# A change to a kernel

A Trainium2 kernel in Tile for eight cores. Each change is traced through the code before it is run; then its result is given, and at the end why.

## The inputs

From the reference program:

~~~python
kernel_name = 'mk_seq_postln_d1_jaxref_r8_d2a7df'
_drawn_inputs = setup_float32
def setup_float32(seed: int=0):
    np.random.seed(seed)
    _w = jnp.asarray
    def _L0_attn_setup():
        import jax, jax.numpy as jnp
        import numpy as np
        B, N, DIM = (2, 256, 128)
        H = 16
        HD = DIM // H
        key = jax.random.key(0)
        ks = jax.random.split(key, 4)
        x = jax.random.normal(ks[0], (B, N, DIM), dtype=jnp.float32)
        w_qkv = jax.random.normal(ks[1], (DIM, 3 * DIM), dtype=jnp.float32) / np.sqrt(DIM)
        w_proj = jax.random.normal(ks[2], (DIM, DIM), dtype=jnp.float32) / np.sqrt(DIM)
        b_proj = jax.random.normal(ks[3], (DIM,), dtype=jnp.float32) * 0.01
        return {'x': x, 'w_qkv': w_qkv, 'w_proj': w_proj, 'b_proj': b_proj}
    _L0_attn_in = _L0_attn_setup()
    def _L0_ffn_setup():
        import jax, jax.numpy as jnp
        import numpy as np
        D_MODEL = 128
        H_SHARED = 256
        H_ROUTED = 128
        N_EXPERTS = 8
        TOP_K = 2
        key = jax.random.key(0)
        ks = jax.random.split(key, 8)
        B, T = (2, 256)
        sc_d = 1.0 / np.sqrt(D_MODEL)
        sc_hs = 1.0 / np.sqrt(H_SHARED)
        sc_hr = 1.0 / np.sqrt(H_ROUTED)
        return {'x': jax.random.normal(ks[0], (B, T, D_MODEL), dtype=jnp.float32), 'router_w': jax.random.normal(ks[1], (N_EXPERTS, D_MODEL), dtype=jnp.float32) * sc_d, 'router_bias': jnp.zeros((N_EXPERTS,), dtype=jnp.float32), 'sw1': jax.random.normal(ks[2], (D_MODEL, H_SHARED), dtype=jnp.float32) * sc_d, 'sw3': jax.random.normal(ks[3], (D_MODEL, H_SHARED), dtype=jnp.float32) * sc_d, 'sw2': jax.random.normal(ks[4], (H_SHARED, D_MODEL), dtype=jnp.float32) * sc_hs, 'ew1': jax.random.normal(ks[5], (N_EXPERTS, D_MODEL, H_ROUTED), dtype=jnp.float32) * sc_d, 'ew2': jax.random.normal(ks[6], (N_EXPERTS, H_ROUTED, D_MODEL), dtype=jnp.float32) * sc_hr}
    _L0_ffn_in = _L0_ffn_setup()
    _d = {'L0_attn_x': _L0_attn_in['x'], 'L0_attn_w_qkv': _L0_attn_in['w_qkv'], 'L0_attn_w_proj': _L0_attn_in['w_proj'], 'L0_attn_b_proj': _L0_attn_in['b_proj'], 'L0_ffn_router_w': _L0_ffn_in['router_w'], 'L0_ffn_router_bias': _L0_ffn_in['router_bias'], 'L0_ffn_sw1': _L0_ffn_in['sw1'], 'L0_ffn_sw3': _L0_ffn_in['sw3'], 'L0_ffn_sw2': _L0_ffn_in['sw2'], 'L0_ffn_ew1': _L0_ffn_in['ew1'], 'L0_ffn_ew2': _L0_ffn_in['ew2']}
    _x0 = _d['L0_attn_x']
    _d['L0_attn_x'] = jax.random.normal(jax.random.fold_in(jax.random.key(0), 1), (8, 1024, 128), dtype=_x0.dtype)
    del _x0
    return _d
def setup_float32(seed=0):
    import zlib
    import numpy as np
    out = dict(_drawn_inputs(seed))
    spreads = {'L0_ffn_router_bias': (0.0, 0.1)}
    factors = {}
    for name, (base, spread) in spreads.items():
        noise = np.random.default_rng([zlib.crc32(name.encode()), seed]).standard_normal(out[name].shape)
        drawn = base * np.exp(spread * noise) if base else spread * noise
        out[name] = jnp.asarray(drawn.astype(out[name].dtype))
    for name, factor in factors.items():
        out[name] = (out[name] * factor).astype(out[name].dtype)
    return out
def setup_inputs():
    return {k: jnp.asarray(v).astype(jnp.bfloat16) for k, v in setup_float32(0).items()}
~~~

## The kernel

This version passes the check below.

~~~python
import concourse.tile as tile
from concourse import bass, mybir
from concourse.masks import make_identity
from concourse.kernels.custom_comms.mesh import tile_mesh_allgather_device
BF = mybir.dt.bfloat16
F32 = mybir.dt.float32
I32 = mybir.dt.int32
I16 = mybir.dt.int16
ACTF = mybir.ActivationFunctionType
OP = mybir.AluOpType
ET = mybir.EngineType
NT = 1024
H = 16
HD = 8
D_ = 128
E = 8
LOG2E = 1.4426950408889634
LN2 = 0.6931471805599453
QS = (HD ** -0.5) * LOG2E * 128.0
ESC = LN2 / 128.0
PA = 0.33203125
PB = 0.66796875
STEP = 1.335
INF = 1.0e9
BLOCKS = [(0, 4), (4, 2), (6, 2)]
def input_shard_spec():
    return {"L0_attn_x": (("core_a", "core_b", "hbm"), None, None)}
def kernel(tc, ins, outs):
    nc = tc.nc
    out = outs[0]
    x = ins["L0_attn_x"]
    with (
        tc.sbuf_pool(name="const", bufs=1) as cp,
        tc.sbuf_pool(name="pp", bufs=8) as pp,
        tc.sbuf_pool(name="dp", bufs=6) as dp,
        tc.sbuf_pool(name="work", bufs=2) as wp,
        tc.psum_pool(name="psd", bufs=1) as psd,
        tc.psum_pool(name="pav", bufs=1) as pav,
        tc.tile_pool(name="dr", bufs=2, space=bass.MemoryType.DRAM) as dr,
        tc.manual_schedule(engines={ET.PE, ET.Activation, ET.DVE}),
    ):
        X = cp.tile([128, 8, D_], BF, name="X")
        xr = x[0].rearrange("(p t) c -> p t c", t=8)
        W = cp.tile([128, 384], BF, name="W")
        nc.sync.dma_start(out=X[:, 0:4, :], in_=xr[:, 0:4, :])
        nc.scalar.dma_start(out=W[:], in_=ins["L0_attn_w_qkv"][:, :])
        nc.sync.dma_start(out=X[:, 4:8, :], in_=xr[:, 4:8, :])
        rw8 = cp.tile([8, 128], BF, name="rw8")
        nc.sync.dma_start(out=rw8[:], in_=ins["L0_ffn_router_w"][:, :])
        rbias = cp.tile([128, 8], BF, name="rbias")
        nc.sync.dma_start(out=rbias[:], in_=ins["L0_ffn_router_bias"][:].unsqueeze(0).to_broadcast([128, 8]))
        bproj = cp.tile([1, D_], BF, name="bproj")
        nc.sync.dma_start(out=bproj[:], in_=ins["L0_attn_b_proj"][:].unsqueeze(0))
        Wp = cp.tile([128, D_], BF, name="Wp")
        nc.sync.dma_start(out=Wp[:], in_=ins["L0_attn_w_proj"][:, :])
        sw1 = cp.tile([128, 256], BF, name="sw1")
        nc.sync.dma_start(out=sw1[:], in_=ins["L0_ffn_sw1"][:, :])
        sw3 = cp.tile([128, 256], BF, name="sw3")
        nc.sync.dma_start(out=sw3[:], in_=ins["L0_ffn_sw3"][:, :])
        sw2 = cp.tile([128, 2, D_], BF, name="sw2")
        nc.sync.dma_start(out=sw2[:], in_=ins["L0_ffn_sw2"].rearrange("(k p) d -> p k d", p=128))
        ew1 = cp.tile([128, E, 128], BF, name="ew1")
        nc.sync.dma_start(out=ew1[:], in_=ins["L0_ffn_ew1"].rearrange("e d h -> d e h"))
        ew2 = cp.tile([128, E, D_], BF, name="ew2")
        nc.sync.dma_start(out=ew2[:], in_=ins["L0_ffn_ew2"].rearrange("e h d -> h e d"))
        ident = cp.tile([128, 128], BF, name="ident")
        make_identity(nc, ident[:])
        identf = cp.tile([128, 128], F32, name="identf")
        make_identity(nc, identf[:])
        ones1 = cp.tile([1, 128], BF, name="ones1")
        nc.vector.memset(ones1[:], 1.0)
        mhalf = cp.tile([128, 4], F32, name="mhalf")
        nc.vector.memset(mhalf[:], -0.5)
        Va = cp.tile([128, 8, H, 32], BF, name="Va")
        nc.vector.memset(Va[:], 1.0)
        VA = cp.tile([128, 8, H, 32], BF, name="VA")
        VB = cp.tile([128, 8, H, 32], BF, name="VB")
        nc.gpsimd.memset(VA[:], PA)
        nc.gpsimd.memset(VB[:], PB)
        xT = cp.tile([128, 8, 128], BF, name="xT")
        xTf = xT[:].rearrange("c t p -> c (t p)")
        QT = cp.tile([128, 4, NT], BF, name="QT")
        Qd = cp.tile([128, NT], BF, name="Qd")
        KT = cp.tile([128, NT], BF, name="KT")
        hsel = cp.tile([128, 4], F32, name="hsel")
        nc.vector.tensor_reduce(
            out=hsel[:], in_=identf[:].rearrange("p (g j d) -> p j g d", g=4, j=4), axis=mybir.AxisListType.XY, op=OP.add)
        qsel = cp.tile([128, 1], F32, name="qsel")
        nc.vector.tensor_scalar(out=qsel[:], in0=hsel[:, 0:1], scalar1=QS, scalar2=None, op0=OP.mult)
        def xpose(hf, pool, tag):
            xps = pool.tile([128, 4, 128], BF, name="xps", tag=tag)
            for t in range(4):
                nc.tensor.transpose(xps[:, t, :], X[:, hf * 4 + t, :], ident[:])
            return xps
        def proj_qk(p, qk, half):
            nc.tensor.matmul(p, lhsT=W[:, qk * 128:qk * 128 + 128], rhs=xTf[:, half * 512:half * 512 + 512], start=True, stop=True)
        def misc_k1():
            p = psd.tile([128, 512], F32, name="k1", tag="d")
            proj_qk(p[:], 1, 1)
            nc.vector.tensor_copy(out=KT[:, 512:1024], in_=p[:])
        def mask_q(half, j0):
            c = slice(half * 512, half * 512 + 512)
            for j in range(j0, 4):
                nc.gpsimd.tensor_scalar(out=QT[:, j, c], in0=Qd[:, c], scalar1=hsel[:, j:j + 1], scalar2=1.0, op0=OP.mult, op1=OP.mult)
        def misc_q1():
            p = psd.tile([128, 512], F32, name="q1", tag="d")
            proj_qk(p[:], 0, 1)
            nc.vector.tensor_scalar(out=Qd[:, 512:1024], in0=p[:], scalar1=QS, scalar2=None, op0=OP.mult)
            mask_q(1, 0)
        def misc_v1():
            vps = psd.tile([128, 4, 128], F32, name="vps", tag="d")
            for t in range(4):
                nc.tensor.matmul(vps[:, t, :], lhsT=xT[:, 4 + t, :], rhs=W[:, 256:384], start=True, stop=True)
            evac_v(1, vps)
        def evac_v(hf, vps):
            k = slice(hf * 4, hf * 4 + 4)
            nc.vector.tensor_copy(out=Va[:, k, :, 0:8], in_=vps[:].rearrange("p t (h d) -> p t h d", h=H))
            nc.gpsimd.tensor_scalar(out=VA[:, k, :, 0:8], in0=Va[:, k, :, 0:8], scalar1=PA, scalar2=1.0, op0=OP.mult, op1=OP.mult)
            nc.gpsimd.tensor_scalar(out=VB[:, k, :, 0:8], in0=Va[:, k, :, 0:8], scalar1=PB, scalar2=1.0, op0=OP.mult, op1=OP.mult)
        def misc_rw():
            rwp = psd.tile([128, 8], BF, name="rwp", tag="d")
            nc.tensor.transpose(rwp[:], rw8[:], ident[0:8, 0:8])
            nc.vector.tensor_copy(out=rwT[:], in_=rwp[:])
            nc.vector.tensor_copy(out=rbf[:], in_=rbias[:])
        O = cp.tile([128, 8, H, HD], BF, name="O")
        def ln_stats(y, n):
            st = wp.tile([128, n, 6], F32, name="ln_st")
            mv = wp.tile([128, n, 2], F32, name="ln_mv")
            rs = wp.tile([128, n], F32, name="ln_rs")
            for t in range(n):
                nc.vector.bn_stats(out=st[:, t, :], in_=y[:, t, :])
            for t in range(n):
                nc.vector.bn_aggr(out=mv[:, t, :], in_=st[:, t, :])
            ve = wp.tile([128, n], F32, name="ln_ve")
            nc.gpsimd.tensor_scalar(out=ve[:], in0=mv[:, :, 1], scalar1=1.0, scalar2=1e-5, op0=OP.mult, op1=OP.add)
            nc.gpsimd.tensor_tensor(out=rs[:], in0=ve[:], in1=mhalf[:, 0:n], op=OP.pow)
            return mv, rs
        def ln_apply(dst, y, n, mr):
            mv, rs = mr
            for t in range(n):
                nc.vector.tensor_scalar(
                    out=dst[:, t, :], in0=y[:, t, :], scalar1=mv[:, t, 0:1], scalar2=rs[:, t:t + 1],
                    op0=OP.subtract, op1=OP.mult,
                )
        clock = [0]
        dve_t = [0.0]
        def D(c, after=0.0):
            dve_t[0] = max(dve_t[0], after, clock[0] * STEP + 0.3) + c
            return dve_t[0]
        def PEnow():
            return (clock[0] + 1) * STEP + 0.6
        banks = [(psd, "d")]
        rot = [0]
        gp = []
        def newbank(shape, dt, name):
            rot[0] += 1
            pool, tag = banks[rot[0] % len(banks)]
            return pool.tile(shape, dt, name=name, tag=tag)
        inject = []
        def ffn(t0, T, tail):
            N = T * 128
            ts = lambda i: bass.ts(i, 128)
            sx, sb = str(T), f"_{t0}"
            bank = newbank
            atp = bank([128, T, 128], BF, "atp")
            for t in range(T):
                nc.tensor.transpose(atp[:, t, :], O[:, t0 + t, :, :].rearrange("p h d -> p (h d)"), ident[:])
            aT = wp.tile([128, T, 128], BF, name="aT" + sx)
            nc.vector.tensor_copy(out=aT[:], in_=atp[:])
            e = D(0.06 + 0.07 * T, PEnow())
            yield e, e + 0.2, True
            yp = bank([128, T, D_], F32, "yp")
            for t in range(T):
                nc.tensor.matmul(yp[:, t, :], lhsT=ident[:], rhs=X[:, t0 + t, :], start=True, stop=False)
                nc.tensor.matmul(yp[:, t, :], lhsT=ones1[:], rhs=bproj[:], start=False, stop=False)
                nc.tensor.matmul(yp[:, t, :], lhsT=aT[:, t, :], rhs=Wp[:], start=False, stop=True)
            y1 = wp.tile([128, T, D_], F32, name="y1" + sx, bufs=1)
            mr = ln_stats(yp, T)
            e = D(0.28 * T, PEnow() + 0.2 * T)
            yield INF, e + 0.55 + 0.17 * T, False
            ln_apply(y1, yp, T, mr)
            e = D(0.32 * T)
            yield e, e + 0.1, True
            ytp = bank([128, T, 128], F32, "ytp")
            for t in range(T):
                nc.tensor.transpose(ytp[:, t, :], y1[:, t, :], identf[:])
            yT = wp.tile([128, N], BF, name="yT" + sb, bufs=1)
            yL = wp.tile([128, T, 128], BF, name="yL" + sx, bufs=1)
            yT3 = yT[:].rearrange("d (t p) -> d t p", t=T)
            if tail:
                nc.scalar.copy(yT[:], ytp[:].rearrange("d t p -> d (t p)"))
                nc.vector.tensor_tensor(out=yL[:], in0=ytp[:], in1=yT3, op=OP.subtract)
                yield
            else:
                yTf = wp.tile([128, T, 128], F32, name="yTf" + sx, bufs=1)
                nc.vector.tensor_copy(out=yTf[:], in_=ytp[:])
                nc.gpsimd.tensor_copy(out=yT[:], in_=yTf[:].rearrange("d t p -> d (t p)"))
                nc.gpsimd.tensor_tensor(out=yL[:], in0=yTf[:], in1=yT3, op=OP.subtract)
                e = D(0.06 + 0.14 * T, PEnow())
                yield e, e + 0.3 + 0.55 * T, True
            rp = bank([128, T, E], F32, "rp")
            for t in range(T):
                nc.tensor.matmul(rp[:, t, :], lhsT=yT[:, ts(t)], rhs=rwT[:], start=True, stop=False)
                nc.tensor.matmul(rp[:, t, :], lhsT=yL[:, t, :], rhs=rwT[:], start=False, stop=True)
            if tail:
                aps = [bank([128, N], F32, "ap_") for _ in range(2)]
                for k in range(2):
                    nc.tensor.matmul(aps[k][:], lhsT=sw1[:, ts(k)], rhs=yT[:], start=True, stop=True)
            else:
                yield INF, PEnow() - 0.7, False
            th = wp.tile([128, T, E], F32, name="th" + sx)
            nc.scalar.activation(out=th[:], in_=rp[:], func=ACTF.Tanh, scale=0.5)
            if tail:
                tas = []
                for k in range(2):
                    ta = wp.tile([128, N], F32, name="tat" + sx)
                    nc.scalar.activation(out=ta[:], in_=aps[k][:], func=ACTF.Tanh, scale=0.5)
                    tas.append(ta)
            s = wp.tile([128, T, E], F32, name="s" + sx)
            nc.vector.tensor_scalar(out=s[:], in0=th[:], scalar1=0.5, scalar2=0.5, op0=OP.mult, op1=OP.add)
            sel = wp.tile([128, T, E], F32, name="sel" + sx)
            nc.vector.tensor_tensor(out=sel[:], in0=s[:], in1=rbf[:].unsqueeze(1).to_broadcast([128, T, E]), op=OP.add)
            top = wp.tile([128, T, 8], F32, name="top" + sx)
            for t in range(T):
                nc.vector.max(out=top[:, t, :], in_=sel[:, t, :])
            SH = wp.tile([128, 2, N], BF, name="SH" + sb, bufs=1)
            us = []
            def sh1(k, ap_, ta):
                u = wp.tile([128, N], F32, name="u" + sx)
                nc.vector.scalar_tensor_tensor(out=u[:], in0=ta[:], scalar=1.0, in1=ap_[:], op0=OP.add, op1=OP.mult)
                us.append(u)
            def sh2(k):
                bp = bank([128, N], F32, "bp")
                nc.tensor.matmul(bp[:], lhsT=sw3[:, ts(k)], rhs=yT[:], start=True, stop=True)
                nc.vector.scalar_tensor_tensor(out=SH[:, k, :], in0=us[k][:], scalar=0.5, in1=bp[:], op0=OP.mult, op1=OP.mult)
            if tail:
                sh1(0, aps[0], tas[0])
            nc.vector.memset(top[:, :, 2:8], -3.0e38)
            rep = wp.tile([128, T, E], F32, name="rep" + sx)
            for t in range(T):
                nc.vector.match_replace(out=rep[:, t, :], in_to_replace=top[:, t, :], in_values=sel[:, t, :], imm_value=-3.3e38)
            if tail:
                sh1(1, aps[1], tas[1])
            mask = wp.tile([128, T, E], F32, name="mask" + sx)
            nc.vector.tensor_tensor(out=mask[:], in0=rep[:], in1=sel[:], op=OP.not_equal)
            gs = wp.tile([128, T, E], F32, name="gs" + sx)
            nc.vector.tensor_tensor(out=gs[:], in0=mask[:], in1=s[:], op=OP.mult)
            den = wp.tile([128, T], F32, name="den" + sx)
            nc.vector.tensor_reduce(out=den[:], in_=gs[:], axis=mybir.AxisListType.X, op=OP.add)
            if tail:
                sh2(0)
            de = wp.tile([128, T], F32, name="de" + sx)
            nc.vector.tensor_scalar(out=de[:], in0=den[:], scalar1=1e-9, scalar2=None, op0=OP.add)
            hh = wp.tile([128, T], F32, name="hh" + sx)
            nc.vector.tensor_scalar(out=hh[:], in0=den[:], scalar1=1e-9, scalar2=0.5, op0=OP.is_le, op1=OP.mult)
            rc = wp.tile([128, T], F32, name="rc" + sx)
            nc.vector.reciprocal(out=rc[:], in_=de[:])
            if tail:
                sh2(1)
            rg = wp.tile([128, T], F32, name="rg" + sx)
            nc.vector.scalar_tensor_tensor(out=rg[:], in0=den[:], scalar=1e-9, in1=rc[:], op0=OP.is_gt, op1=OP.mult)
            c1 = wp.tile([128, T, E], F32, name="c1" + sx)
            for t in range(T):
                nc.vector.tensor_scalar(out=c1[:, t, :], in0=s[:, t, :], scalar1=rg[:, t:t + 1], scalar2=hh[:, t:t + 1], op0=OP.mult, op1=OP.add)
            comb = wp.tile([128, T, E], BF, name="comb" + sb)
            nc.vector.tensor_tensor(out=comb[:], in0=c1[:], in1=mask[:], op=OP.mult)
            G = wp.tile([128, E, N], BF, name="G" + sb, bufs=1)
            GC = wp.tile([128, E, N], BF, name="GC" + sb, bufs=1)
            def gelu_mm(e0, n, pool):
                hp = pool.tile([128, n, N], F32, name="hp" + sx, tag="s")
                for i in range(n):
                    nc.tensor.matmul(hp[:, i, :], lhsT=ew1[:, e0 + i, :], rhs=yT[:], start=True, stop=True)
                return hp
            def gelu_act(e0, n, hp):
                nc.scalar.activation(out=G[:, e0:e0 + n, :], in_=hp[:], func=ACTF.Gelu)
            if tail:
                per = 1024 // N
                for e0 in range(0, E, per):
                    gelu_act(e0, per, gelu_mm(e0, per, gp[0]))
                yield
                pe = 4 // T
                for e0 in range(0, E, pe):
                    cb = bank([128, pe, T, 128], F32, "cb")
                    for q in range(pe):
                        for t in range(T):
                            nc.tensor.matmul(cb[:, q, t, :], lhsT=comb[:, t, e0 + q:e0 + q + 1].to_broadcast([128, 128]), rhs=ident[:], start=True, stop=True)
                    nc.vector.tensor_tensor(
                        out=GC[:, e0:e0 + pe, :], in0=G[:, e0:e0 + pe, :], in1=cb[:].rearrange("m q t p -> m q (t p)"), op=OP.mult)
            else:
                e = D(2.6 + 0.25 * T, PEnow() - 0.4)
                yield clock[0] * STEP + 1.0, PEnow(), True
                for k in range(2):
                    ap_ = bank([128, N], F32, "ap_")
                    nc.tensor.matmul(ap_[:], lhsT=sw1[:, ts(k)], rhs=yT[:], start=True, stop=True)
                    yield INF, PEnow() - 0.7, False
                    ta = wp.tile([128, N], F32, name="ta" + sx, bufs=1)
                    nc.scalar.activation(out=ta[:], in_=ap_[:], func=ACTF.Tanh, scale=0.5)
                    sh1(k, ap_, ta)
                    e = D(0.06 + 0.14 * T, PEnow() - 0.3)
                    yield e, e + 0.1, True
                    sh2(k)
                    e = D(0.06 + 0.14 * T, PEnow())
                    yield e, e, True
                ctp = bank([T * E, 128], BF, "ctp")
                nc.tensor.transpose(ctp[:], comb[:].rearrange("p t e -> p (t e)"), ident[:])
                cts = wp.tile([T * E, 128], BF, name="cts" + sx)
                nc.vector.tensor_copy(out=cts[:], in_=ctp[:])
                cbd = dr.tile([T * E, 128], BF, name="cbd" + sx)
                nc.sync.dma_start(out=cbd[:], in_=cts[:])
                cbs = wp.tile([128, T, E, 128], BF, name="cbs" + sb, bufs=1)
                nc.sync.dma_start(out=cbs[:].rearrange("q t e p -> q (t e) p"), in_=cbd[:].unsqueeze(0).to_broadcast([128, T * E, 128]))
                e = D(0.14, PEnow())
                yield e, e, False
                done = []
                per = 1536 // N
                groups = [(e0, min(per, E - e0)) for e0 in range(0, E, per)]
                yield "gelu"
                for e0, n in groups:
                    inject.append((lambda e0=e0, n=n: gelu_mm(e0, n, psa_pool[0]), lambda hp, e0=e0, n=n: (gelu_act(e0, n, hp), done.append(clock[0] * STEP))))
                while len(done) < len(groups):
                    yield 0.0, 0.0, False
                for e0 in range(E):
                    eng = nc.gpsimd if e0 % 2 else nc.vector
                    eng.tensor_tensor(out=GC[:, e0, :].rearrange("h (t p) -> h t p", t=T), in0=G[:, e0, :].rearrange("h (t p) -> h t p", t=T), in1=cbs[:, :, e0, :], op=OP.mult)
                e = max(D(4 * (0.07 + 0.067 * T), done[-1] + 1.4), done[-1] + 1.6 + 1.1 * T)
                yield 0.0, e, True
            op_ = bank([128, T, D_], F32, "op_")
            for t in range(T):
                nc.tensor.matmul(op_[:, t, :], lhsT=yT[:, ts(t)], rhs=ident[:], start=True, stop=False)
                for k in range(2):
                    nc.tensor.matmul(op_[:, t, :], lhsT=SH[:, k, ts(t)], rhs=sw2[:, k, :], start=False, stop=False)
                for e0 in range(E):
                    nc.tensor.matmul(op_[:, t, :], lhsT=GC[:, e0, ts(t)], rhs=ew2[:, e0, :], start=False, stop=(e0 == E - 1))
                if not tail and t < T - 1:
                    yield INF, 0.0, False
            zo = wp.tile([128, T, D_], BF, name="zo" + sb)
            mr = ln_stats(op_, T)
            if not tail:
                e = D(0.28 * T, PEnow() + 0.6)
                yield INF, e + 0.55 + 0.17 * T, False
            ln_apply(zo, op_, T, mr)
            e = D(0.32 * T)
            ev = wp.tile([128, 8, T * D_], BF, name="ev" + sb, bufs=1)
            tile_mesh_allgather_device(
                tc, ev[:], zo[:].rearrange("p t c -> p (t c)"), "R p f -> S p R f", replica_groups=[list(range(8))])
            nc.sync.dma_start(
                out=out.rearrange("r (p t) c -> p r t c", t=8)[:, :, t0:t0 + T, :],
                in_=ev[:].rearrange("p r (t c) -> p r t c", t=T))
            if not tail:
                yield e, INF, False
        stream = [(b, j, kg, g) for b in range(len(BLOCKS)) for j in range(4) for kg in range(2 * BLOCKS[b][1]) for g in range(4)]
        left = list(stream)
        def score(dst, slot):
            b, j, kg, g = slot
            t0, T = BLOCKS[b]
            r, w = 4 // T, T * 128
            R = slice(32 * g, 32 * g + 32)
            for kk in range(r):
                kt = kg * r + kk
                nc.tensor.matmul(
                    dst[:, kk * w:kk * w + w], lhsT=KT[R, kt * 128:kt * 128 + 128],
                    rhs=QT[R, j, t0 * 128:t0 * 128 + w], start=True, stop=True)
        def dve_exp(td):
            ib = dp.tile([128, 512], I16, name="ib")
            nc.vector.tensor_scalar(out=ib[:], in0=td[:], scalar1=16256.0, scalar2=0.0, op0=OP.add, op1=OP.max)
            mb = dp.tile([128, 512], I16, name="mb")
            nc.vector.tensor_scalar(out=mb[:], in0=ib[:], scalar1=0x7F, scalar2=0x3F80, op0=OP.bitwise_and, op1=OP.bitwise_or)
            eb = dp.tile([128, 512], I16, name="eb")
            nc.vector.tensor_scalar(out=eb[:], in0=ib[:], scalar1=0x7F80, scalar2=None, op0=OP.bitwise_and)
            em = dp.tile([128, 512], BF, name="em")
            nc.vector.tensor_tensor(out=em[:], in0=ib[:].bitcast(BF), in1=mb[:].bitcast(BF), op=OP.mult)
            return [(VA, em), (VB, eb[:].bitcast(BF))]
        avt = {}
        cnt = {}
        need = {}
        def avs(items):
            for (b, j, kg, g), rhs_list in items:
                t0, T = BLOCKS[b]
                r, w = 4 // T, T * 128
                if (b, j) not in avt:
                    avt[(b, j)] = pav.tile([128, 512], F32, name="avt", tag="av")
                A = avt[(b, j)]
                for n, (V, P) in enumerate(rhs_list):
                    for kk in range(r):
                        c = cnt.get((b, j, g), 0)
                        cnt[(b, j, g)] = c + 1
                        first, final = c == 0, c == need[(b, j, g)] - 1
                        cw = w if first or final else 256
                        for c0 in range(0, w, cw):
                            nc.tensor.matmul(
                                A[32 * g:32 * g + 32, c0:c0 + cw], lhsT=V[:, kg * r + kk, 4 * g + j, :],
                                rhs=P[:, kk * w + c0:kk * w + c0 + cw],
                                start=first, stop=final, tile_position=(0, 32 * g))
        def finish_group(b, j):
            t0, T = BLOCKS[b]
            w = T * 128
            A = avt.pop((b, j))
            As = wp.tile([128, 512], BF, name="As")
            nc.vector.tensor_copy(out=As[:, 0:w], in_=A[:, 0:w])
            return As
        def finish_group2(b, j, As):
            t0, T = BLOCKS[b]
            tp = pav.tile([128, T, 4, 32], BF, name="tp", tag="av")
            for t in range(T):
                nc.tensor.transpose(tp[:, t, :, :].rearrange("p g d -> p (g d)"), As[:, t * 128:t * 128 + 128], ident[:])
            rec = wp.tile([128, T, 4, 1], F32, name="rec" + str(T))
            nc.vector.reciprocal(out=rec[:], in_=tp[:, :, :, 8:9])
            nc.vector.tensor_tensor(
                out=O[:, t0:t0 + T, :, :].rearrange("p t (g j) d -> p t j g d", j=4)[:, :, j], in0=tp[:, :, :, 0:8],
                in1=rec[:].to_broadcast([128, T, 4, 8]), op=OP.mult)
        rwT = cp.tile([128, 8], BF, name="rwT")
        rbf = cp.tile([128, 8], F32, name="rbf")
        gens = []
        psa_pool = []
        with tc.psum_pool(name="psa", bufs=2) as psa:
            psa_pool.append(psa)
            inflight = []
            psd_free = [0.0]
            for slot in stream:
                q = (slot[0], slot[1], slot[3])
                need[q] = need.get(q, 0) + 4 // BLOCKS[slot[0]][1]
            def prefetch(use_dve):
                if inject:
                    mm, act = inject.pop(0)
                    inflight.append((None, act, mm()))
                    return
                if not left:
                    return
                slots = [left.pop(0) for _ in range(min(3, len(left)))]
                t = psa.tile([128, 3, 512], F32, name="sc", tag="s")
                for u, slot in enumerate(slots):
                    score(t[:, u, :], slot)
                dv = []
                if use_dve and len(left) > 6:
                    slot = left.pop(0)
                    need[(slot[0], slot[1], slot[3])] += 4 // BLOCKS[slot[0]][1]
                    td = psd.tile([128, 512], F32, name="sd", tag="d")
                    score(td[:], slot)
                    dv.append((slot, dve_exp(td)))
                    e = D(0.6, PEnow() - 0.1)
                    psd_free[0] = e
                    dv.append(D(0.8))
                inflight.append((slots, t, dv))
            xa = psd.tile([128, 2, 128], BF, name="xa", tag="d")
            xb = pav.tile([128, 2, 128], BF, name="xb", tag="av")
            for t in range(2):
                nc.tensor.transpose(xa[:, t, :], X[:, t, :], ident[:])
            for t in range(2):
                nc.tensor.transpose(xb[:, t, :], X[:, 2 + t, :], ident[:])
            nc.vector.tensor_copy(out=xT[:, 0:2, :], in_=xa[:])
            nc.scalar.copy(xT[:, 2:4, :], xb[:])
            lq = psa.tile([128, 512], F32, name="lq", tag="s")
            lk = psa.tile([128, 512], F32, name="lk", tag="s")
            proj_qk(lq[:], 0, 0)
            proj_qk(lk[:], 1, 0)
            nc.vector.tensor_scalar(out=QT[:, 0, 0:512], in0=lq[:], scalar1=qsel[:], scalar2=None, op0=OP.mult)
            nc.scalar.copy(KT[:, 0:512], lk[:])
            x1 = xpose(1, pav, "av")
            v0 = psd.tile([128, 4, 128], F32, name="v0", tag="d")
            for t in range(4):
                nc.tensor.matmul(v0[:, t, :], lhsT=xT[:, t, :], rhs=W[:, 256:384], start=True, stop=True)
            nc.vector.tensor_scalar(out=Qd[:, 0:512], in0=lq[:], scalar1=QS, scalar2=None, op0=OP.mult)
            prefetch(False)
            evac_v(0, v0)
            nc.vector.tensor_copy(out=xT[:, 4:8, :], in_=x1[:])
            mask_q(0, 1)
            prefetch(False)
            dve_t[0] = 0.8
            pend = [misc_k1, misc_v1, misc_q1, misc_rw]
            avq = []
            fin = []
            hold = 0.0
            i = -1
            while inflight:
                i += 1
                clock[0] = i
                slots, sc, dv = inflight.pop(0)
                if slots is None:
                    sc(dv)
                else:
                    n = len(slots)
                    P = pp.tile([128, 3, 512], BF, name="P")
                    nc.scalar.activation(out=P[:, 0:n, :], in_=sc[:, 0:n, :], func=ACTF.Exp, scale=ESC)
                    for u, slot in enumerate(slots):
                        avq.append((0.0, slot, [(Va, P[:, u, :])]))
                    if dv:
                        avq.append((dv[1], dv[0][0], dv[0][1]))
                pe_t = (i + 1) * STEP
                def run(bank_turn):
                    for gn in gens:
                        if gn[1] <= (pe_t if bank_turn else i * STEP + 0.2) and gn[2] == bank_turn and (not bank_turn or psd_free[0] <= pe_t):
                            r = next(gn[0])
                            if r == "gelu":
                                gn[1], gn[2] = (0.0, False) if gelu_ok(gn) else (INF, "gelu")
                                continue
                            if r[0] > 0.0:
                                psd_free[0] = r[0]
                            gn[1], gn[2] = r[1], r[2]
                def gelu_ok(gn):
                    if gn is gens[-1] and len(gens) == 2:
                        gens[0][1], gens[0][2] = 0.0, False
                        return True
                    return False
                run(False)
                want = not any(gn[2] is True and gn[1] <= pe_t + STEP for gn in gens) and not pend
                prefetch(want and dve_t[0] <= pe_t + 0.5 and psd_free[0] <= pe_t + 0.1)
                while fin and (fin[0][0] <= pe_t or not inflight):
                    _, b, j, As = fin.pop(0)
                    finish_group2(b, j, As)
                    hold = D(0.35, PEnow() - 0.1)
                    if j == 3 and b < 2:
                        gens.append([ffn(BLOCKS[b][0], BLOCKS[b][1], False), hold + 0.1, True])
                if pe_t >= hold and not fin and avq:
                    key = avq[0][1][0:2]
                    same = [it for it in avq if it[1][0:2] == key]
                    ready = [it for it in same if it[0] <= pe_t or not inflight]
                    if inflight:
                        ready = ready[:7]
                    avq = [it for it in avq if not any(it is x for x in ready)]
                    avs([(it[1], it[2]) for it in ready])
                    if len(ready) == len(same) and all(cnt.get(key + (g,)) == need[key + (g,)] for g in range(4)):
                        As = finish_group(*key)
                        e = D(0.06 + 0.14 * BLOCKS[key[0]][1], PEnow() + 0.5)
                        fin.append((e, key[0], key[1], As))
                if pend and psd_free[0] <= pe_t:
                    pend.pop(0)()
                    psd_free[0] = D(0.65, PEnow())
                run(True)
            while avq or fin:
                if avq:
                    key = avq[0][1][0:2]
                    same = [it for it in avq if it[1][0:2] == key]
                    avq = [it for it in avq if it[1][0:2] != key]
                    avs([(it[1], it[2]) for it in same])
                    fin.append((0, key[0], key[1], finish_group(*key)))
                _, b, j, As = fin.pop(0)
                finish_group2(b, j, As)
        with (
            tc.psum_pool(name="pg", bufs=2) as pg,
            tc.psum_pool(name="pt", bufs=2) as pt,
        ):
            gp.append(pg)
            banks[:] = [(psd, "d"), (pav, "av"), (pt, "t"), (pt, "t")]
            bf = ffn(BLOCKS[2][0], BLOCKS[2][1], True)
            for gen in [bf] + [gn[0] for gn in gens]:
                for r in gen:
                    assert r != "gelu"
~~~

## The check

Each version is built for the chip and then run in the instruction-level simulator with its race detector on. The run must end, and the outputs must be finite and agree with the reference within bounds. A version can fail by a data race, a semaphore race, a deadlock, NaN or inf, wrong values, a read of memory that it has not written, or a refusal by the build. The simulator fills memory that was never written with NaN and refuses most reads of bytes that still belong to an earlier tile. Tile gives a tile its slot at its first write; tiles of one tag take their slots in the order in which the code first writes them, while other ready work may be reordered; a deadlock over slots is found when the kernel is built.

## Change 1, to the kernel above

~~~diff
--- before.py
+++ after.py
@@ -22,7 +22,9 @@
 PB = 0.66796875
 STEP = 1.335
 INF = 1.0e9
-BLOCKS = [(0, 4), (4, 2), (6, 2)]
+BLOCKS = [(0, 4), (4, 2), (6, 1), (7, 1)]
+LAST = len(BLOCKS) - 1
+GELU_AFTER = 4
 def input_shard_spec():
     return {"L0_attn_x": (("core_a", "core_b", "hbm"), None, None)}
 def kernel(tc, ins, outs):
@@ -72,11 +74,11 @@
         mhalf = cp.tile([128, 4], F32, name="mhalf")
         nc.vector.memset(mhalf[:], -0.5)
         Va = cp.tile([128, 8, H, 32], BF, name="Va")
-        nc.vector.memset(Va[:], 1.0)
+        nc.vector.memset(Va[:].rearrange("p t h d -> p (t h d)").bitcast(I32), 0x3F803F80)
         VA = cp.tile([128, 8, H, 32], BF, name="VA")
         VB = cp.tile([128, 8, H, 32], BF, name="VB")
-        nc.gpsimd.memset(VA[:], PA)
-        nc.gpsimd.memset(VB[:], PB)
+        nc.gpsimd.memset(VA[:].rearrange("p t h d -> p (t h d)").bitcast(I32), 0x3EAA3EAA)
+        nc.gpsimd.memset(VB[:].rearrange("p t h d -> p (t h d)").bitcast(I32), 0x3F2B3F2B)
         xT = cp.tile([128, 8, 128], BF, name="xT")
         xTf = xT[:].rearrange("c t p -> c (t p)")
         QT = cp.tile([128, 4, NT], BF, name="QT")
@@ -157,6 +159,7 @@
             pool, tag = banks[rot[0] % len(banks)]
             return pool.tile(shape, dt, name=name, tag=tag)
         inject = []
+        starts = {}
         def ffn(t0, T, tail):
             N = T * 128
             ts = lambda i: bass.ts(i, 128)
@@ -198,6 +201,22 @@
                 nc.gpsimd.tensor_tensor(out=yL[:], in0=yTf[:], in1=yT3, op=OP.subtract)
                 e = D(0.06 + 0.14 * T, PEnow())
                 yield e, e + 0.3 + 0.55 * T, True
+            G = wp.tile([128, E, N], BF, name="G" + sb, bufs=1)
+            GC = wp.tile([128, E, N], BF, name="GC" + sb, bufs=1)
+            def gelu_mm(e0, n, pool):
+                hp = pool.tile([128, n, N], F32, name="hp" + sx, tag="s")
+                for i in range(n):
+                    nc.tensor.matmul(hp[:, i, :], lhsT=ew1[:, e0 + i, :], rhs=yT[:], start=True, stop=True)
+                return hp
+            def gelu_act(e0, n, hp):
+                nc.scalar.activation(out=G[:, e0:e0 + n, :], in_=hp[:], func=ACTF.Gelu)
+            done = []
+            per = 1536 // N
+            groups = [(e0, min(per, E - e0)) for e0 in range(0, E, per)]
+            for e0, n in groups:
+                starts.setdefault(t0, []).append((
+                    lambda e0=e0, n=n: gelu_mm(e0, n, psa_pool[0]),
+                    lambda hp, e0=e0, n=n: (gelu_act(e0, n, hp), done.append(clock[0] * STEP))))
             rp = bank([128, T, E], F32, "rp")
             for t in range(T):
                 nc.tensor.matmul(rp[:, t, :], lhsT=yT[:, ts(t)], rhs=rwT[:], start=True, stop=False)
@@ -264,19 +283,9 @@
                 nc.vector.tensor_scalar(out=c1[:, t, :], in0=s[:, t, :], scalar1=rg[:, t:t + 1], scalar2=hh[:, t:t + 1], op0=OP.mult, op1=OP.add)
             comb = wp.tile([128, T, E], BF, name="comb" + sb)
             nc.vector.tensor_tensor(out=comb[:], in0=c1[:], in1=mask[:], op=OP.mult)
-            G = wp.tile([128, E, N], BF, name="G" + sb, bufs=1)
-            GC = wp.tile([128, E, N], BF, name="GC" + sb, bufs=1)
-            def gelu_mm(e0, n, pool):
-                hp = pool.tile([128, n, N], F32, name="hp" + sx, tag="s")
-                for i in range(n):
-                    nc.tensor.matmul(hp[:, i, :], lhsT=ew1[:, e0 + i, :], rhs=yT[:], start=True, stop=True)
-                return hp
-            def gelu_act(e0, n, hp):
-                nc.scalar.activation(out=G[:, e0:e0 + n, :], in_=hp[:], func=ACTF.Gelu)
-            if tail:
-                per = 1024 // N
-                for e0 in range(0, E, per):
-                    gelu_act(e0, per, gelu_mm(e0, per, gp[0]))
+            if tail:
+                for mm, act in starts.pop(t0):
+                    act(mm())
                 yield
                 pe = 4 // T
                 for e0 in range(0, E, pe):
@@ -311,18 +320,12 @@
                 nc.sync.dma_start(out=cbs[:].rearrange("q t e p -> q (t e) p"), in_=cbd[:].unsqueeze(0).to_broadcast([128, T * E, 128]))
                 e = D(0.14, PEnow())
                 yield e, e, False
-                done = []
-                per = 1536 // N
-                groups = [(e0, min(per, E - e0)) for e0 in range(0, E, per)]
-                yield "gelu"
-                for e0, n in groups:
-                    inject.append((lambda e0=e0, n=n: gelu_mm(e0, n, psa_pool[0]), lambda hp, e0=e0, n=n: (gelu_act(e0, n, hp), done.append(clock[0] * STEP))))
                 while len(done) < len(groups):
                     yield 0.0, 0.0, False
-                for e0 in range(E):
-                    eng = nc.gpsimd if e0 % 2 else nc.vector
-                    eng.tensor_tensor(out=GC[:, e0, :].rearrange("h (t p) -> h t p", t=T), in0=G[:, e0, :].rearrange("h (t p) -> h t p", t=T), in1=cbs[:, :, e0, :], op=OP.mult)
-                e = max(D(4 * (0.07 + 0.067 * T), done[-1] + 1.4), done[-1] + 1.6 + 1.1 * T)
+                for t in range(T):
+                    eng = nc.gpsimd if T > 1 and t == T - 1 else nc.vector
+                    eng.tensor_tensor(out=GC[:, :, ts(t)], in0=G[:, :, ts(t)], in1=cbs[:, t, :, :], op=OP.mult)
+                e = max(D(0.62 * max(1, T - 1), done[-1] + 1.4), done[-1] + (3.8 if T > 1 else 0))
                 yield 0.0, e, True
             op_ = bank([128, T, D_], F32, "op_")
             for t in range(T):
@@ -371,6 +374,7 @@
             nc.vector.tensor_tensor(out=em[:], in0=ib[:].bitcast(BF), in1=mb[:].bitcast(BF), op=OP.mult)
             return [(VA, em), (VB, eb[:].bitcast(BF))]
         avt = {}
+        AVB = []
         cnt = {}
         need = {}
         def avs(items):
@@ -378,14 +382,15 @@
                 t0, T = BLOCKS[b]
                 r, w = 4 // T, T * 128
                 if (b, j) not in avt:
-                    avt[(b, j)] = pav.tile([128, 512], F32, name="avt", tag="av")
+                    c0 = 0 if T == 4 else 256 * (j % 2)
+                    avt[(b, j)] = AVB[0][:, c0:c0 + w]
                 A = avt[(b, j)]
                 for n, (V, P) in enumerate(rhs_list):
                     for kk in range(r):
                         c = cnt.get((b, j, g), 0)
                         cnt[(b, j, g)] = c + 1
                         first, final = c == 0, c == need[(b, j, g)] - 1
-                        cw = w if first or final else 256
+                        cw = w if first or final else min(w, 256)
                         for c0 in range(0, w, cw):
                             nc.tensor.matmul(
                                 A[32 * g:32 * g + 32, c0:c0 + cw], lhsT=V[:, kg * r + kk, 4 * g + j, :],
@@ -399,8 +404,9 @@
             nc.vector.tensor_copy(out=As[:, 0:w], in_=A[:, 0:w])
             return As
         def finish_group2(b, j, As):
+            print("FIN", b, j, clock[0])
             t0, T = BLOCKS[b]
-            tp = pav.tile([128, T, 4, 32], BF, name="tp", tag="av")
+            tp = newbank([128, T, 4, 32], BF, "tp")
             for t in range(T):
                 nc.tensor.transpose(tp[:, t, :, :].rearrange("p g d -> p (g d)"), As[:, t * 128:t * 128 + 128], ident[:])
             rec = wp.tile([128, T, 4, 1], F32, name="rec" + str(T))
@@ -415,6 +421,7 @@
         with tc.psum_pool(name="psa", bufs=2) as psa:
             psa_pool.append(psa)
             inflight = []
+            injected = []
             psd_free = [0.0]
             for slot in stream:
                 q = (slot[0], slot[1], slot[3])
@@ -467,6 +474,8 @@
             prefetch(False)
             dve_t[0] = 0.8
             pend = [misc_k1, misc_v1, misc_q1, misc_rw]
+            due = [2, 4, 99, 99]
+            AVB.append(pav.tile([128, 512], F32, name="avb", tag="av"))
             avq = []
             fin = []
             hold = 0.0
@@ -488,29 +497,26 @@
                 pe_t = (i + 1) * STEP
                 def run(bank_turn):
                     for gn in gens:
-                        if gn[1] <= (pe_t if bank_turn else i * STEP + 0.2) and gn[2] == bank_turn and (not bank_turn or psd_free[0] <= pe_t):
-                            r = next(gn[0])
-                            if r == "gelu":
-                                gn[1], gn[2] = (0.0, False) if gelu_ok(gn) else (INF, "gelu")
-                                continue
+                        if gn[1] <= (pe_t if bank_turn else i * STEP + 0.2) and gn[2] == bank_turn and (not bank_turn or psd_free[0] <= pe_t + 0.4):
+                            r = next(gn[0]); print("GEN", i, gens.index(gn), [round(v,1) if v is not True and v is not False else v for v in r], round(dve_t[0],1), round(pe_t,1))
                             if r[0] > 0.0:
                                 psd_free[0] = r[0]
                             gn[1], gn[2] = r[1], r[2]
-                def gelu_ok(gn):
-                    if gn is gens[-1] and len(gens) == 2:
-                        gens[0][1], gens[0][2] = 0.0, False
-                        return True
-                    return False
+                if GELU_AFTER in starts and not injected:
+                    injected.append(1)
+                    for t0 in sorted(starts):
+                        inject.extend(starts.pop(t0))
                 run(False)
-                want = not any(gn[2] is True and gn[1] <= pe_t + STEP for gn in gens) and not pend
-                prefetch(want and dve_t[0] <= pe_t + 0.5 and psd_free[0] <= pe_t + 0.1)
-                while fin and (fin[0][0] <= pe_t or not inflight):
+                want = not any(gn[2] is True and gn[1] <= pe_t for gn in gens) and not pend and not (fin and fin[0][0] <= pe_t + 0.3)
+                prefetch(want and dve_t[0] <= pe_t + 1.2 and psd_free[0] <= pe_t + 0.5)
+                while fin and ((fin[0][0] <= pe_t and psd_free[0] <= pe_t + 0.4) or not inflight):
                     _, b, j, As = fin.pop(0)
                     finish_group2(b, j, As)
-                    hold = D(0.35, PEnow() - 0.1)
-                    if j == 3 and b < 2:
-                        gens.append([ffn(BLOCKS[b][0], BLOCKS[b][1], False), hold + 0.1, True])
-                if pe_t >= hold and not fin and avq:
+                    e = D(0.35, PEnow() - 0.1)
+                    psd_free[0] = e
+                    if j == 3 and b < LAST:
+                        gens.append([ffn(BLOCKS[b][0], BLOCKS[b][1], False), e + 0.1, True])
+                if pe_t >= hold and avq:
                     key = avq[0][1][0:2]
                     same = [it for it in avq if it[1][0:2] == key]
                     ready = [it for it in same if it[0] <= pe_t or not inflight]
@@ -522,7 +528,9 @@
                         As = finish_group(*key)
                         e = D(0.06 + 0.14 * BLOCKS[key[0]][1], PEnow() + 0.5)
                         fin.append((e, key[0], key[1], As))
-                if pend and psd_free[0] <= pe_t:
+                        hold = e if BLOCKS[key[0]][1] == 4 else 0.0
+                if pend and (psd_free[0] <= pe_t or i >= due[0]):
+                    due.pop(0)
                     pend.pop(0)()
                     psd_free[0] = D(0.65, PEnow())
                 run(True)
@@ -540,8 +548,14 @@
             tc.psum_pool(name="pt", bufs=2) as pt,
         ):
             gp.append(pg)
-            banks[:] = [(psd, "d"), (pav, "av"), (pt, "t"), (pt, "t")]
-            bf = ffn(BLOCKS[2][0], BLOCKS[2][1], True)
-            for gen in [bf] + [gn[0] for gn in gens]:
-                for r in gen:
-                    assert r != "gelu"
+            psa_pool[0] = pg
+            banks[:] = [(psd, "d"), (pt, "t"), (pt, "t")]
+            live = [ffn(BLOCKS[LAST][0], BLOCKS[LAST][1], True)] + [gn[0] for gn in gens]
+            while live:
+                for gen in list(live):
+                    if next(gen, "end") == "end":
+                        live.remove(gen)
+                    for t0 in sorted(starts):
+                        if t0 != BLOCKS[LAST][0]:
+                            for mm, act in starts.pop(t0):
+                                act(mm())
~~~

### Trace

1. Hunks in order.
 - `BLOCKS` becomes four blocks: T = 4, 2, 1, 1.
 - The `Va`, `VA`, `VB` memsets become I32 patterns.
 - `starts` collects gelu jobs early; `G`, `GC` and `gelu_mm` move up; the tail takes its own entry.
 - The GC product goes per tile `t`.
 - `avs` uses slices of one bank, `AVB[0]`, in place of an `avt` tile per group; `cw` is clipped.
 - `finish_group2` takes `tp` from `newbank` (psd tag "d", bufs=1) instead of pav.
 - `due` can force two misc jobs; the gates on `psd_free` loosen; `not fin` leaves the avs gate.
 - The last phase rotates three banks and steps all generators in turn. Prints are added.

2. Memset patterns. 0x3F80 is bf16 1.0. 0x3EAA is 2^-2·(1+42/128) = 0.33203125, which is PA. 0x3F2B is 2^-1·(1+43/128) = 0.66796875, which is PB. Each row holds 8·16·32 bf16, a whole number of words. Is the I32 constant rounded through fp32? 0x3F803F80 fits in 24 significant bits; the other two do not. The Trainium skill does not say how a nonzero integer memset constant is encoded, so this stays a residual risk to the DVE share of the softmax denominator.

3. Slots per block are 4·2T·4: 128, 64, 32, 32, total 256 as before. For T=1, r=4, w=128, and `kg` runs 0..1, covering 8 key tiles. `min(w, 256)` gives one matmul of 128 columns. Shapes agree.

4. Shared bank `avb`. Could the first matmul of group j+1 clear the bits of a group still open? The Trainium skill's PSUM page says `first_mm` clears bits over the whole bank and quadrant, not data. `key = avq[0][1][0:2]` serves one key only, and an item not ready stays at the head, so j drains before j+1 starts. Group j is then complete, and the clearing does not touch its data. Its `As` copy is issued before j+1's matmuls, and Tile serializes PE against DVE within one bank of one tensor. That copy closes the hazard.

5. Gelu jobs. N=512 gives groups 3,3,2; N=256 gives 6,2; N=128 gives one of 8. In psa these need at most 3 banks, the size of `sc`. In pg the N=128 tile is 2 banks, so 2·2 + 2 (pt) + 1 + 1 = 8 banks. An entry of block 0 or 1 reaching pg would need 3 banks per slot and 10 in all. Block 1 registers some five generator steps after its start, with only part of the 64 slots of blocks 2 and 3 still to come, so injection inside the main loop is the likely case.

6. GC. `cbs[:, t, :, :]` and `G[:, :, ts(t)]` are both [128, 8, 128] in SBUF, legal on DVE and GpSimd. `done` is nonempty by then. No trouble here.

7. Misc jobs by i = 2 and 4 at the latest: no generator exists yet, and each job reads its own psd tile before returning. Closed.

8. The psd slot in the main loop. A generator that yields `INF` first (after `yp`, `rp`, `ap_`, or in `op_`) keeps its psd tile until a later step. While `psd_free` is INF, `run(True)`, the DVE prefetch and the ordinary branch of `fin` are all shut, and the misc jobs are long over. False-turn steps of another generator allocate no bank. The ordinary path holds.

9. The end of the main loop. The branch `or not inflight` skips the `psd_free` test, and `while avq or fin:` has no test at all. The last P always puts block 3, j=3 into `fin`, and `finish_group2` then calls `newbank([128, T, 4, 32], BF, "tp")`: psd "d", one slot. Formerly this tile was in pav and independent of the generators. Is psd possibly held then? Suppose a generator is suspended after `yp`: its reader `ln_apply` is traced later, in the last phase. The `tp` transposes wait on PE for the slot; DVE's `reciprocal` of `tp` stands ahead of `ln_apply` in the manual DVE order. That is a cycle. Nothing printed forces a generator to leave such a state first.

10. How likely is a hold? Block 2's generator starts with roughly eight iterations left (32 slots at three or four per trip, less the pipeline lag). Block 0 holds `op_` for three INF yields and then a statistics yield. Block 1 needs about seventeen steps and competes with `tp` for the same bank. Busy states therefore crowd the end, though the exact one depends on the `D` arithmetic.

11. The last phase. One step of each live generator goes in turn over psd, pt, pt. The tail's fifth step allocates `rp`, `aps[0]`, `aps[1]`: all three slots, before any other generator may move. If block 1 or 2 has the `psd` bank held over its yield, one of those matmuls waits for a reader traced later, on a queue behind instructions that need `rp` or `aps`. That is again a cycle. The old loop ran the tail to its end first, with four banks and another hand-over point.

12. Shared SBUF tags of the T=1 pair. `y1` and `yL` with sx "1" have bufs=1, and `u1` has two slots. If block 2 is suspended between `sh1` and `sh2`, the tail's two `u` tiles need the held slot, whose reader comes later. If it is suspended after `ln_apply`, the tail's `y1` waits the same way. Blocks 2 and 3 now overlap closely, so this is a third place for the same fault.

13. `op_` of block 1 (T=2) is held over two yields, while the tail and block 2 may each allocate one bank per round. Such allocations over three slots can reach the held one before `ln_apply`, if block 1 has `op_` ahead of it.

14. Remaining points. The last yield of a generator sets `gn[1]` to INF, so no StopIteration arises in `run`. Prints handle the three-tuples. New "1" tags add a few KiB; that growth is small.

15. Weighing. Numerics and bank accumulation close, apart from the memset constant. The weak point is slot order: unguarded `tp` on the single psd slot, then round-robin stepping over three banks and shared T=1 tags. Each cycle depends on where the generators stop, which the printed lines do not prevent. The forecast is a deadlock over slots found at build; a pass would need fortunate stopping points at both hand-overs.

Verdict before the run: it deadlocks (chance of passing: 35 in 100).

### Result

The version deadlocked.

~~~text
concourse.bass_interp.DeadlockException: Deadlock detected!
Tile yp_2255 (needed by I-2256, InstMatmult from kernel.py::177) is waiting for a slot of tag 'd' of pool 'psd' (bufs=1); all of that tag's slots are held by op__2233.
If the tiles on a line above must be live at the same time, raise bufs= for their tag or give some of them another tag.
Core 0, ins I-2257, InstMatmult from kernel.py::178 deadlocked waiting for instruction I-2256, InstMatmult from kernel.py::177 to start in instruction I-2257
Core 0, ins I-2258, InstMatmult from kernel.py::179 deadlocked waiting for instruction I-2257, InstMatmult from kernel.py::178 to start in instruction I-2258
Core 0, ins I-2263, InstBNStats from kernel.py::133 deadlocked waiting for instruction I-2258, InstMatmult from kernel.py::179 to complete in instruction I-2263
Core 0, ins I-2264, InstBNStatsAggregate from kernel.py::135 deadlocked waiting for instruction I-2263, InstBNStats from kernel.py::133 to complete in instruction I-2264
Core 0, ins I-2266, InstTensorScalarPtr from kernel.py::137 deadlocked waiting for instruction I-2264, InstBNStatsAggregate from kernel.py::135 to complete in instruction I-2266
Core 0, ins I-2267, InstTensorTensor from kernel.py::138 deadlocked waiting for instruction I-2266, InstTensorScalarPtr from kernel.py::137 to complete in instruction I-2267
Core 0, ins I-2268, InstMatmult from kernel.py::332 deadlocked waiting for instruction I-2258, InstMatmult from kernel.py::179 to start in instruction I-2268
Core 0, ins I-2269, InstMatmult from kernel.py::334 deadlocked waiting for instruction I-2268, InstMatmult from kernel.py::332 to start in instruction I-2269
Core 0, ins I-2270, InstMatmult from kernel.py::334 deadlocked waiting for instruction I-2269, InstMatmult from kernel.py::334 to start in instruction I-2270
Core 0, ins I-2271, InstMatmult from kernel.py::336 deadlocked waiting for in
~~~

## Trying a fix

Step 13 has the mechanism. Three `newbank` calls after op__2233, the tail's yp_2255 (I-2256) returns to psd; I-2268 resumes `op_`, likely block 0's. A turn must never end on an `INF` yield. Step 12's shared `y1`, `yL` and `u` need separate tags.

~~~diff
--- before.py
+++ after.py
@@ -178,5 +178,5 @@
                 nc.tensor.matmul(yp[:, t, :], lhsT=ones1[:], rhs=bproj[:], start=False, stop=False)
                 nc.tensor.matmul(yp[:, t, :], lhsT=aT[:, t, :], rhs=Wp[:], start=False, stop=True)
-            y1 = wp.tile([128, T, D_], F32, name="y1" + sx, bufs=1)
+            y1 = wp.tile([128, T, D_], F32, name="y1" + sb, bufs=1)
             mr = ln_stats(yp, T)
             e = D(0.28 * T, PEnow() + 0.2 * T)
@@ -189,5 +189,5 @@
                 nc.tensor.transpose(ytp[:, t, :], y1[:, t, :], identf[:])
             yT = wp.tile([128, N], BF, name="yT" + sb, bufs=1)
-            yL = wp.tile([128, T, 128], BF, name="yL" + sx, bufs=1)
+            yL = wp.tile([128, T, 128], BF, name="yL" + sb, bufs=1)
             yT3 = yT[:].rearrange("d (t p) -> d t p", t=T)
             if tail:
@@ -246,5 +246,5 @@
             us = []
             def sh1(k, ap_, ta):
-                u = wp.tile([128, N], F32, name="u" + sx)
+                u = wp.tile([128, N], F32, name="u" + sb, bufs=2 if tail else 1)
                 nc.vector.scalar_tensor_tensor(out=u[:], in0=ta[:], scalar=1.0, in1=ap_[:], op0=OP.add, op1=OP.mult)
                 us.append(u)
@@ -554,5 +554,8 @@
             while live:
                 for gen in list(live):
-                    if next(gen, "end") == "end":
+                    r = next(gen, "end")
+                    while r is not None and r[0] == INF:
+                        r = next(gen, "end")
+                    if r == "end":
                         live.remove(gen)
                     for t0 in sorted(starts):
~~~

No PSUM bank or ln_mv tile now outlives a turn of the last phase, and blocks 2 and 3 share no SBUF tile that does. The new `y1` and `yL` tags add 0.75 KiB per partition, while single `u` slots for the first three blocks save more. The final `tp` tiles stood ahead of I-2256 on PE, so they got their slot. The I32 memset constants remain untested and are the main doubt. Chance of passing: 72 in 100.

The patched version passed the check.

The run confirms that the four edits together close the cycle; none was tested alone, and the patched version was not run on a chip. By the code it is the loop edit that removes the order in the message: it finishes `op_` within its turn, before the tail's `yp`. Blocks 2 and 3 do still share an SBUF tag over a yield, `aT1`, but it has two slots for their two tiles. The patch cures the fault. It gives up turn-taking inside `INF` stretches, even where the held bank is in `pt`. "A turn must never end on an `INF` yield" is too strong: another generator must also be able to allocate the held slot. Step 9's final `tp` stays unguarded.

## Why change 1 failed

The rule comes from the code and the message: a slot is released only after its last access, so no other generator's matmul may be queued for it ahead of the holder's remaining matmuls on the in-order PE. Before the change the last phase ran the tail to its end first, over four banks, and then each other generator to its end. For an `op_` allocated in that phase, no turn was taken by another generator between two of its parts.

On a chip. The build stops while the instructions are being ordered, so no program exists and nothing reaches a chip.

The trace in hindsight. Step 13 decided it: a bank allocated by another generator reaches the slot of an `op_` still held over its yields. It takes block 1's `op_` as the case; the message does not name the block. Step 11 supplied the round-robin over three banks.

Steps 10 and 13 hold, and so does step 11 for a bank held in `psd`. The counts recompute: 32 slots per unit of T, `rp` and both `aps` in the tail's fifth step, and three INF yields of `op_` for T=4.

Step 15 put step 9's `tp` first; the message names `yp`, which is queued on PE behind the final `tp`, so `tp` had its slot at this stopping point. The patched version leaves that place as it was. It does separate step 12's `y1`, `yL` and `u` for blocks 2 and 3, but no run shows that those tags alone would have deadlocked. The memsets are unchanged in it, so the pass shows, for the simulator only, that they keep the outputs within the bounds; it does not show that the two constants are written exactly.

To carry over. When generators that hold tiles across yields are stepped in turn, list every tile alive at each yield, and check that no other generator's first write needs a held slot while a remaining writer or reader of the held tile is queued, on an in-order engine, behind that write or behind an instruction that waits for it.
